# A change to a kernel

A Trainium2 kernel in raw Bass. Each change is traced through the code before it is run; then its result is given, and at the end why.

## The inputs

From the reference program:

~~~python
kernel_name = 'mk_macaron_d1_jaxref_r8_7b8864'
_drawn_inputs = setup_inputs
def setup_inputs(seed: int=0):
    np.random.seed(seed)
    _w = jnp.asarray
    def _L0_attn_setup():
        import jax, jax.numpy as jnp
        import numpy as np
        B, S, E, H, G = (2, 256, 256, 16, 4)
        D = E // H
        key = jax.random.key(seed)
        ks = jax.random.split(key, 7)
        scale = 1.0 / np.sqrt(E)
        x = jax.random.normal(ks[0], (B, S, E), dtype=jnp.float32)
        Wq = jax.random.normal(ks[1], (H, E, D), dtype=jnp.float32) * scale
        bq = jax.random.normal(ks[2], (H, D), dtype=jnp.float32) * 0.02
        Wk = jax.random.normal(ks[3], (G, E, D), dtype=jnp.float32) * scale
        bk = jax.random.normal(ks[4], (G, D), dtype=jnp.float32) * 0.02
        Wv = jax.random.normal(ks[5], (G, E, D), dtype=jnp.float32) * scale
        bv = jax.random.normal(ks[6], (G, D), dtype=jnp.float32) * 0.02
        return {'x': x, 'Wq': Wq, 'bq': bq, 'Wk': Wk, 'bk': bk, 'Wv': Wv, 'bv': bv}
    _L0_attn_in = _L0_attn_setup()
    def _L0_ffn_setup():
        import jax, jax.numpy as jnp
        import numpy as np
        H, I, E = (256, 512, 8)
        B, S = (2, 256)
        key = jax.random.key(seed)
        ks = jax.random.split(key, 5)
        scale = 0.02
        return {'hidden_states': jax.random.normal(ks[0], (B, S, H), dtype=jnp.float32), 'router_w': jax.random.normal(ks[1], (H, E), dtype=jnp.float32) * scale, 'gate_w': jax.random.normal(ks[2], (E, H, I), dtype=jnp.float32) * scale, 'up_w': jax.random.normal(ks[3], (E, H, I), dtype=jnp.float32) * scale, 'down_w': jax.random.normal(ks[4], (E, I, H), dtype=jnp.float32) * scale}
    _L0_ffn_in = _L0_ffn_setup()
    _d = {'L0_attn_x': _L0_attn_in['x'], 'L0_attn_Wq': _L0_attn_in['Wq'], 'L0_attn_bq': _L0_attn_in['bq'], 'L0_attn_Wk': _L0_attn_in['Wk'], 'L0_attn_bk': _L0_attn_in['bk'], 'L0_attn_Wv': _L0_attn_in['Wv'], 'L0_attn_bv': _L0_attn_in['bv'], 'L0_ffn_router_w': _L0_ffn_in['router_w'], 'L0_ffn_gate_w': _L0_ffn_in['gate_w'], 'L0_ffn_up_w': _L0_ffn_in['up_w'], 'L0_ffn_down_w': _L0_ffn_in['down_w']}
    _x0 = _d['L0_attn_x']
    _d['L0_attn_x'] = jax.random.normal(jax.random.fold_in(jax.random.key(seed), 1), (8, 256, 256), dtype=_x0.dtype)
    del _x0
    return _d
def setup_inputs(seed=0):
    import zlib
    import numpy as np
    out = dict(_drawn_inputs(seed))
    spreads = {}
    factors = {'L0_attn_bq': 8.0,
     'L0_attn_bk': 8.0,
     'L0_ffn_router_w': 4.376,
     'L0_ffn_gate_w': 4.08,
     'L0_ffn_up_w': 4.045,
     'L0_ffn_down_w': 4.043}
    for name, (base, spread) in spreads.items():
        noise = np.random.default_rng([zlib.crc32(name.encode()), seed]).standard_normal(out[name].shape)
        drawn = base * np.exp(spread * noise) if base else spread * noise
        out[name] = jnp.asarray(drawn.astype(out[name].dtype))
    for name, factor in factors.items():
        out[name] = (out[name] * factor).astype(out[name].dtype)
    return out
~~~

## The kernel

This version passes the check below. Parts that the changes do not touch are left out, as marked.

~~~python
from contextlib import ExitStack, nullcontext
import concourse.bass as bass
import numpy as np
from concourse import mybir
F32 = mybir.dt.float32
BF16 = mybir.dt.bfloat16
I32 = mybir.dt.int32
ALU = mybir.AluOpType
ACT = mybir.ActivationFunctionType
AX = mybir.AxisListType
P = 128
B, S, H = 8, 256, 256
T = B * S
NT = T // P
C = H // P
TB = S // P
NE, I = 8, 512
IC = I // P
NS = NT + NE - 1
WE = 3 * C * I
NH, NG, D = 16, 4, 16
HG = NH // NG
PAD = 2 * T
EPS = 1e-5
RSQRT_MAGIC = float(0x5F3759DF)
NEG = -1e30
Q_PART = (0, 0, 0, 2, 1, 1)
K_PART = (2, 1, 0, 0, 0, 1)
# ... lines 29 to 34 stand in the diff
CONST_N = sum(CONST.values())
CONSTB = {"identb": P, "before": P, "ones": P, "iota": P, "mask": HG * P}
CONSTB_AT = dict(zip(CONSTB, np.cumsum([0] + list(CONSTB.values())[:-1]).tolist()))
CONSTB_N = sum(CONSTB.values())
def split_partitions(a, n):
    (row, p), *cols = a.ap
    return bass.AP(a.tensor, a.offset, [[row * (p // n), n], [row, p // n], [1, int(np.prod([c for _, c in cols]))]])
def constants():
    p = np.arange(P)
    f = np.zeros((P, CONST_N), np.float32)
    b = np.zeros((P, CONSTB_N), np.float32)
    def put(a, at, name, v):
        v = np.asarray(v, np.float32).reshape(-1, np.asarray(v).shape[-1])
        a[:, at[name]:at[name] + v.shape[1]] = v
    put(f, CONST_AT, "ident", np.eye(P))
    put(f, CONST_AT, "c128", np.arange(NS + 1)[None] * P)
    put(f, CONST_AT, "desc", NE - np.arange(NE)[None])
    put(f, CONST_AT, "lower", (np.arange(NE)[None, :] < np.arange(NE)[:, None]).reshape(1, -1))
    put(f, CONST_AT, "jrow", np.arange(NS)[None])
    toks = np.zeros((P, NT, 2))
# ... lines 55 to 57 left out
    put(b, CONSTB_AT, "identb", np.eye(P))
# ... lines 59 to 61 left out
    put(b, CONSTB_AT, "mask", np.tile(np.where(p[None, :] > p[:, None], NEG, 0.0), (1, HG)))
    return f, b
def macaron(nc, x, wq, bq, wk, bk, wv, bv, router, gate, up, down, constf, constb, zrow,
            out):
    with ExitStack() as ctx:
        def sb(name, shape, dt=F32):
            return ctx.enter_context(nc.sbuf_tensor(name, shape, dt))
# ... lines 69 to 78 left out
        xn = sb("xn", [P, 2, TB, H])
        xnT = sb("xnT", [P, 2, C, S])
        xnr = sb("xnr", [P, TB, H])
        xnrT = sb("xnrT", [P, C, S])
        wr = sb("wr", [P, C, NE])
        wq_s = sb("wq_s", [P, C, NH * D])
        wk_s = sb("wk_s", [P, C, NG * D])
        wv_s = sb("wv_s", [P, C, NG * D])
        bq_s = sb("bq_s", [P, 2])
        bk_s = sb("bk_s", [NG * D, 1])
        bv_s = sb("bv_s", [P, NG * D])
# ... lines 90 to 94 left out
        hv = sb("hv", [P, NT], I32)
        rs = sb("rs", [P, NT], I32)
        nw = sb("nw", [P, NT])
        lg = sb("lg", [P, NT, NE])
        sg = sb("sg", [P, NT, NE])
        mx = sb("mx", [P, NT])
        eq = sb("eq", [P, NT, NE])
        pm = sb("pm", [P, NT])
        oh = sb("oh", [P, NT, NE], BF16)
        tot = sb("tot", [P, NE])
        tgt = sb("tgt", [P, NE, NT])
        ntl = sb("ntl", [P, NE])
        lw = sb("lw", [P, NE, NE])
        bt = sb("bt", [P, 3, NE])
        rk = sb("rk", [P, NT, NE])
        pos = sb("pos", [P, NT])
        eg = sb("eg", [1, NS, NE])
        ef = sb("ef", [1, 2, NS])
        eoff = sb("eoff", [1, NS + 1], I32)
# ... lines 114 to 120 stand in the diff
        R1 = sb("R1", [P, NT, P], BF16)
        J5 = sb("J5", [P, NT, 5, NS], BF16)
        sl = sb("sl", [P, 5, NS])
        tf = sb("tf", [P, 2, NS])
        sidx = sb("sidx", [P, NS], I32)
        gidx = sb("gidx", [P, NS], I32)
        mp2 = sb("mp2", [P, 2, NS])
        area = sb("area", [P, QB * (NH + NG) * S // 2])
        xn0 = area[:, 0:NT * H].rearrange("p (t f) -> p t f", t=NT)
        lgT = area[0:NE, NT * H:NT * H + T]
        def part(at, *shape):
            n = int(np.prod(shape))
            names = "abc"[:len(shape)]
            v = area[:, at:at + n]
            if len(shape) > 1:
                v = v.rearrange(f"p ({' '.join(names)}) -> p {' '.join(names)}",
                                **dict(zip(names, shape)))
            return v, at + n
        xg, used = part(0, XG, 2 * H)
        xT, used = part(used, 2, C, P)
        sil, used = part(used, 2, I)
        hh, used = part(used, 2, I)
        hT, used = part(used, 2, IC, P)
# ... lines 144 to 153 stand in the diff
        V = sb("V", [P, VB, TB, NG, 2 * D])
        mxa = sb("mxa", [P, 2, TB, NH])
        nmx = sb("nmx", [P, TB, NH], BF16)
        mT = sb("mT", [NH, S], BF16)
        fin = sb("fin", [1, 2])
        PT = sb("PT", [P, 2, 3 * 512])
        OT = sb("OT", [P, 2, S])
        rc = sb("rc", [P, TB, HG])
        at = sb("at", [P, TB, HG * D])
        bank = [ctx.enter_context(nc.psum_tensor(f"bank{i}", [P, 512], F32)) for i in range(8)]
        bankm = bank[6][:, 0:P].bitcast(BF16)
        def cst(name):
            return cf[:, CONST_AT[name]:CONST_AT[name] + CONST[name]]
        def cstb(name):
            return cb[:, CONSTB_AT[name]:CONSTB_AT[name] + CONSTB[name]]
        ident, identb = cst("ident"), cstb("identb")
        rsf = rs[:].bitcast(F32)
        s_x = [sem(f"s_x{b}") for b in range(B)]
        s_cst = sem("s_cst")
# ... lines 173 to 175 left out
        s_const = sem("s_const")
        dve = sem("dve")
        pool = sem("pool")
        s_st = [sem(f"s_st{k}") for k in range(3)]
        s_rs = [sem(f"s_rs{k}") for k in range(3)]
        s_xn = [sem(f"s_xn{k}") for k in range(3)]
        s_xp = [sem(f"s_xp{k}") for k in range(3)]
        s_xs = [sem(f"s_xs{k}") for k in range(3)]
# ... lines 184 to 213 left out
        a_q32 = sem("a_q32")
        a_k32 = sem("a_k32")
        a_v = sem("a_v")
        a_qh = sem("a_qh")
        a_qr = sem("a_qr")
        a_qm = sem("a_qm")
        a_ql = sem("a_ql")
        a_qs = [sem(f"a_qs{i}") for i in range(QB)]
        a_a = sem("a_a")
        a_am = sem("a_am")
        a_nm = sem("a_nm")
        a_mp = sem("a_mp")
        a_ms = sem("a_ms")
        a_mq = [sem(f"a_mq{i}") for i in range(QB)]
        a_st = sem("a_st")
        a_e = sem("a_e")
        a_pm = sem("a_pm")
        a_o = sem("a_o")
        a_os = sem("a_os")
        a_ot = sem("a_ot")
# ... lines 234 to 240 stand in the diff
        def ln_sums(k, t, seen):
            if t % TB == 0:
                nc.vector.wait_ge((s_x, s_x2)[k][t // TB], 16)
            nc.vector.bn_stats(bn[:, t, :], xt[:, t, :]).then_inc(dve, 1)
            seen[0] += 1
        def ln_stats(k, i, seen):
            t0, t1 = tiles(k, i)
            nc.vector.wait_ge(dve, seen[0])
            for t in range(t0, t1):
                nc.vector.bn_aggr(mv[:, t, :], bn[:, t, :]).then_inc(dve, 1)
            seen[0] += t1 - t0
            nc.vector.wait_ge(dve, seen[0])
            link(nc.vector.tensor_scalar(ve[:, t0:t1], mv[:, t0:t1, 1], EPS, None, ALU.add), seen)
            link(nc.vector.tensor_scalar(hv[:, t0:t1], ve[:, t0:t1].bitcast(I32), 1, None,
                                         ALU.arith_shift_right), seen)
            nc.vector.tensor_scalar(rs[:, t0:t1], hv[:, t0:t1], -1.0, RSQRT_MAGIC,
                                    ALU.mult, ALU.add).then_inc(s_st[k], 1)
        def link(ins, seen):
            seen[0] += 1
# ... lines 260 to 268 left out
        def newton(v, r, n, done, seen):
# ... lines 270 to 276 left out
            last.then_inc(done, 1)
        def newton_dve(v, r, n, done, seen, k=0, beside=()):
# ... lines 279 to 295 left out
            last.then_inc(done, 1)
        def ln_newton(k, i, seen):
            t0, t1 = tiles(k, i)
            v, r, n = ve[:, t0:t1], rsf[:, t0:t1], nw[:, t0:t1]
            (nc.gpsimd if i else nc.vector).wait_ge(s_st[k], i + 1)
            if i:
                newton(v, r, n, s_rs[k], seen)
            else:
                newton_dve(v, r, n, s_rs[k], seen, k, range(*tiles(k, 1)))
        def of_round(a, b):
            a = a.rearrange("p (b t) -> p b t", t=TB)
# ... lines 307 to 310 left out
        def round_tiles(b):
            return ([TB * (b - 1) + i for i in range(TB)] if b >= 1 else []) + \
                   ([TB * (b + 5) + i for i in range(TB)] if b + 5 < B else [])
        def round_stats_next(b, seen):
            nc.vector.wait_ge(s_x2[b + 5], 16)
            for t in range(TB * (b + 5), TB * (b + 6)):
                mark(nc.vector.bn_stats(bn[:, t, :], xt[:, t, :]), seen)
        def round_stats_done(b, seen):
            nc.vector.wait_ge(a_x3, NG * b)
            for t in range(TB * (b - 1), TB * b):
                mark(nc.vector.bn_stats(bn[:, t, :], xt[:, t, :]), seen)
        def round_aggr(b, seen):
            nc.vector.wait_ge(dve, seen[0])
            for t in round_tiles(b):
                mark(nc.vector.bn_aggr(mv[:, t, :], bn[:, t, :]), seen)
        def round_eps(b, seen):
            nc.vector.wait_ge(dve, seen[0])
            mark(nc.vector.tensor_scalar(of_round(ve[:], b), of_round(mv[:, :, 1], b), EPS, None, ALU.add), seen)
        def round_half(b, seen):
            nc.vector.wait_ge(dve, seen[0])
            mark(nc.vector.tensor_scalar(of_round(hv[:], b), of_round(ve[:].bitcast(I32), b), 1, None,
                                         ALU.arith_shift_right), seen)
        def round_guess(b, seen):
            nc.vector.wait_ge(dve, seen[0])
            nc.vector.tensor_scalar(of_round(rs[:], b), of_round(hv[:], b), -1.0, RSQRT_MAGIC,
                                    ALU.mult, ALU.add).then_inc(s_st[2], 1)
        def round_newton(b, seen):
            eng, steps = (nc.vector, newton_dve) if b == B else (nc.gpsimd, newton)
# ... lines 339 to 350 stand in the diff
            for i in which:
                t = TB * b + i
                eng.tensor_scalar(dst[:, i, :], xt[:, t, :], mv[:, t, 0:1], rsf[:, t:t + 1],
                                        ALU.subtract, ALU.mult).then_inc(s_xn[k], 1)
        def ln_transpose(k, b, ps):
            src = (xn0[:, TB * b:TB * b + TB], xn[:, b % 2], xnr[:])[k]
            nc.tensor.wait_ge(s_xn[k], TB * (b + 1))
            o = ps[:].rearrange("p (c s) -> p c s", c=C)
            for i in range(TB):
                for c in range(C):
                    last = nc.tensor.transpose(o[:, c, i * P:(i + 1) * P],
                                               src[:, i, c * P:(c + 1) * P], ident)
            last.then_inc(s_xp[k], 1)
        def ln_evacuate(k, b, ps):
            nc.scalar.wait_ge(s_xp[k], b + 1)
            dst = xnT[:, b % 2] if k < 2 else xnrT[:]
            nc.scalar.copy(dst, ps[:].rearrange("p (c s) -> p c s", c=C)).then_inc(s_xs[k], 1)
        def logits(b, ps):
            src = xnrT[:]
            nc.tensor.wait_ge(s_xs[2], b + 1)
            for i in range(TB):
# ... lines 372 to 375 left out
        def logits_rows(b):
            nc.tensor.wait_ge(s_xs[0], b + 1)
            if b >= 2:
                nc.tensor.wait_ge(s_lt, b - 1)
            for c in range(C):
                last = nc.tensor.matmul(bank[4 + b % 2][0:NE, 0:S], wr[:, c, :], xnT[:, b % 2, c, :],
                                        start=(c == 0), stop=(c == C - 1))
            last.then_inc(s_lr, 1)
        def logits_rows_copy(b):
            nc.scalar.wait_ge(s_lr, b + 1)
            nc.scalar.copy(lgT[:, S * b:S * b + S], bank[4 + b % 2][0:NE, 0:S]).then_inc(s_lt, 1)
# ... lines 387 to 392 left out
        def logits_copy(b, ps):
            nc.vector.wait_ge(s_lp[1], b + 1)
            nc.vector.tensor_copy(lg[:, TB * b:TB * b + TB, :],
                                  ps[:, 0:TB * NE].rearrange("p (t e) -> p t e", e=NE)).then_inc(s_ls[1], 1)
        def rows_written(eng, l):
            eng.wait_ge(s_row[l], 16 * (l + 1) * B)
        def write_rows(eng, l, b):
            k = 2 * l
            src = xn0[:, TB * b:TB * b + TB] if k == 0 else xnr[:]
            dst = (lnrows, rows)[l][S * b:S * b + S, :].rearrange("(t p) f -> p t f", p=P)
            eng.wait_ge(s_xn[k], TB * (b + 1))
            if l == 1:
                eng.dma_start(dst[:, :, 0:H], xt[:, TB * b:TB * b + TB, :]).then_inc(s_row[l], 16)
            eng.dma_start(dst[:, :, l * H:l * H + H], src).then_inc(s_row[l], 16)
        def slot_values(eng, l, t):
            h = NT // 2
            return eng.tensor_tensor(J5[:, t:t + h], J[:, t:t + h, :].unsqueeze(2).to_broadcast([P, h, 5, NS]),
                                     vals[:, t:t + h, :].unsqueeze(3).to_broadcast([P, h, 5, NS]), ALU.mult)
# ... lines 411 to 414 left out
        def route_dve(l, seen):
# ... lines 416 to 427 left out
            link(v.tensor_tensor(mr[:], mx[:], mh[:, :, 0], ALU.subtract), seen)
# ... lines 429 to 432 left out
            v.tensor_tensor(vals[:, :, 4], mr[:], mh[:, :, 1], ALU.subtract).then_inc(s_va[l], 1)
# ... lines 434 to 458 left out
            v.tensor_tensor(J[:], jt[:].unsqueeze(2).to_broadcast([P, NT, NS]),
                            cst("jrow").unsqueeze(1).to_broadcast([P, NT, NS]),
                            ALU.is_equal).then_inc(s_jj[l], 1)
            h = NT // 2
            for t in (0, h):
                v.tensor_tensor(R1[:, t:t + h, :], cstb("iota").unsqueeze(1).to_broadcast([P, h, P]),
# ... lines 465 to 468 left out
            link(v.tensor_tensor(eg[:], bt[0:1, 1, :].unsqueeze(1).to_broadcast([1, NS, NE]),
                                 cst("jrow")[0:1, :].unsqueeze(2).to_broadcast([1, NS, NE]), ALU.is_le), seen)
# ... lines 471 to 474 left out
            v.tensor_copy(eoff[:, 0:NS], ef[:, 1, :]).then_inc(s_ix[l], 1)
            v.tensor_copy(eoff[:, NS:NS + 1], bt[0:1, 1, NE - 1:NE]).then_inc(s_ix[l], 1)
            v.wait_ge(s_sl[l], 1)
            link(v.tensor_copy(sl[:], bank[5][:, 0:5 * NS].rearrange("p (k j) -> p k j", k=5)), seen)
# ... lines 479 to 488 left out
        def route_pe(l):
# ... lines 490 to 492 left out
            pe.matmul(bank[4][:, 0:P], cstb("before"), o2, start=True, stop=False)
            for s in range(1, NT):
                pe.matmul(bank[4][:, s * NE:P], cstb("ones"), o2[:, 0:P - s * NE],
                          start=False, stop=(s == NT - 1))
            for t in range(NT):
                last = pe.matmul(bank[4][:, P:P + NE], cstb("ones"), oh[:, t, :],
                                 start=(t == 0), stop=(t == NT - 1))
            last.then_inc(s_rk[l], 1)
            for t in range(NT):
# ... lines 502 to 506 left out
                last = pe.matmul(bank[5][:, 0:5 * NS], R1[:, t, :],
                                 J5[:, t].rearrange("p k j -> p (k j)"), start=(t == 0), stop=(t == NT - 1))
            last.then_inc(s_sl[l], 1)
        def tiles_used(eng, l):
            eng.wait_ge(s_ix[l], 4)
            return eng.value_load(eoff[0:1, NS:NS + 1], min_val=NT, max_val=NS)
        def if_tile(eng, used, j):
            return nullcontext() if j < NT else eng.If(used > j)
        def ffn_steps(eng, used, step, last_step):
            for j in range(NS):
                if j > NT - 1:
                    with eng.If(used == j):
                        last_step(j)
                with if_tile(eng, used, j):
                    step(j)
            with eng.If(used == NS):
                last_step(NS)
        def gather_from(table, dst, j, done):
            nc.gpsimd.indirect_dma_start(
                dst, None, table, bass.IndirectOffsetOnAxis(ap=gidx[:, bass.ds(j, 1)], axis=0)).then_inc(done, 16)
# ... lines 527 to 537 left out
        def scattered(used, l):
            p = nc.gpsimd
            for j in range(NT - OB, NS):
# ... lines 541 to 544 left out
        def ffn_pool(l):
# ... lines 546 to 554 left out
            for j in range(1, NS + 1):
# ... lines 556 to 559 left out
                if n < NS:
# ... lines 561 to 589 left out
        def ffn_gate_up(l, j, off):
# ... lines 591 to 595 left out
            for m, done in ((0, f_gp), (1, f_up)):
# ... lines 597 to 600 left out
                last.then_inc(done[l], 1)
# ... lines 602 to 611 left out
        def ffn_pe(l):
# ... lines 613 to 617 left out
            def step(j):
# ... lines 619 to 624 left out
                else:
                    ffn_transpose_hidden(l, j - 1)
                    if j + 1 < NS:
                        ffn_transpose(l, j + 1)
                ffn_gate_up(l, j, offs[j])
                for n in ([j + 1] if j + 1 < NT else []) + ([j + NS - NT + 1] if NT <= j + NS - NT + 1 < NS
# ... lines 631 to 642 left out
        def ffn_act(l):
            a = nc.scalar
            def copy_hidden(n):
# ... lines 646 to 648 left out
                a.copy(hT[:, n % 2], bank[4][:].rearrange("p (i s) -> p i s", i=IC)).then_inc(f_hs[l], 1)
# ... lines 650 to 657 left out
        def ffn_dve(l):
# ... lines 659 to 673 left out
            def step(j):
                if j == 0:
                    copy_tile(0)
                if j + 1 < NS:
# ... lines 678 to 686 left out
        def a_proj_q(b, ps=bank[7]):
            pe = nc.tensor
            pe.wait_ge(s_xs[1], b + 1)
            for m in range(2):
                for c in range(C):
                    last = pe.matmul(ps[:, m * S:(m + 1) * S], wq_s[:, c, m * P:(m + 1) * P],
                                     xnT[:, b % 2, c, :], start=(c == 0), stop=(c == C - 1))
            last.then_inc(a_q, 1)
        def a_proj_kv(b, ps=bank[6]):
            pe = nc.tensor
            for c in range(C):
                pe.matmul(ps[0:NG * D, 0:S], wk_s[:, c, :], xnT[:, b % 2, c, :],
                          start=(c == 0), stop=(c == C - 1))
            for i in range(TB):
                for c in range(C):
                    last = pe.matmul(ps[:, S + i * NG * D:S + (i + 1) * NG * D],
                                     xnT[:, b % 2, c, i * P:(i + 1) * P], wv_s[:, c, :],
                                     start=(c == 0), stop=(c == C - 1))
            last.then_inc(a_kv, 1)
        def a_split_act(b, ps=bank[7]):
            a = nc.scalar
            a.wait_ge(a_q, b + 1)
            if b >= 1:
                a.wait_ge(a_qr, 2 * b)
            for m in range(2):
                last = a.activation(q32[:, m, :], ps[:, m * S:(m + 1) * S], ACT.Identity,
                                    bias=bq_s[:, m:m + 1])
# ... lines 714 to 765 stand in the diff
            use = b // QB
            return 16 * (len(Q_PART) + len(K_PART)) * (use + 1) + 16 * use
        def a_max_row(sp, b):
            r = b % QB
            sp.wait_ge(a_ms, b + 1)
            sp.dma_start(Qs[KROWS:KROWS + 1, r].rearrange("o h s -> o (h s)"), mT[:]).then_inc(a_mq[r], 16)
        def a_max_pe(m, u):
            pe = nc.tensor
            b, g = divmod(m, NG)
            r = b % QB
            if g == 0 and u == 0:
                pe.wait_ge(a_qs[r], stacks_written(b))
            n = 3 * m + u
            if n >= 2:
                pe.wait_ge(a_am, n - 1)
            o = bank[3 + n % 2]
            if u == 0:
                for h in range(HG):
                    pe.matmul(o[:, h * P:(h + 1) * P], Qs[:, r, HG * g + h, 0:P],
                              Ks[:, r, g, 0:P], start=(h == 0), stop=False)
                last = pe.matmul(o[:], identb, cstb("mask"), start=False, stop=True)
            else:
                for h in range(2):
                    pe.matmul(o[:, h * S:(h + 1) * S], Qs[:, r, HG * g + 2 * (u - 1) + h, P:S],
                              Ks[:, r, g, :], start=(h == 0), stop=False)
                last = pe.matmul(o[:].rearrange("p (h k) -> p h k", h=2)[:, :, P:S], identb,
                                 cstb("mask")[:, 0:2 * P].rearrange("p (h k) -> p h k", h=2),
# ... lines 793 to 813 left out
        def a_neg_pe(b):
            pe = nc.tensor
            pe.wait_ge(a_nm, b + 1)
            for i in range(TB):
                last = pe.transpose(bankm[0:NH, i * P:(i + 1) * P], nmx[:, i, :], identb)
            last.then_inc(a_mp, 1)
        def a_neg_copy(b):
            v = nc.vector
            v.wait_ge(a_mp, b + 1)
            if b >= 1:
                v.wait_ge(a_mq[(b - 1) % QB], 16 * ((b - 1) // QB + 1))
            v.tensor_copy(mT[:], bankm[0:NH, 0:S]).then_inc(a_ms, 1)
        def a_scores(n, u):
            pe = nc.tensor
            b, g = divmod(n, NG)
            r = b % QB
            if g == 0 and u == 0:
                pe.wait_ge(a_mq[r], 16 * (b // QB + 1))
# ... lines 832 to 837 left out
            else:
                rhs = Qs[:, r, HG * g:HG * g + HG, P:S]
# ... lines 840 to 842 left out
        def a_exp(n, u):
# ... lines 844 to 847 left out
            a.activation(PT[:, n % 2, u * 512:(u + 1) * 512], bank[u][:], ACT.Exp,
                         scale=D ** -0.5).then_inc(a_e, 1)
# ... lines 850 to 856 left out
        def a_values(n):
# ... lines 858 to 860 left out
            pe.wait_ge(a_v, b + 1)
            if n >= 1:
                pe.wait_ge(a_os, n)
            c0 = (n % 2) * S
            for h in range(HG):
                pe.matmul(bank[5][32 * h:32 * h + 32, c0:c0 + S], V[:, b % VB, 0, g, :],
                          PT[:, n % 2, h * S:(h + 1) * S], start=True, stop=False, tile_position=(0, 32 * h))
            for h in range(HG):
                last = pe.matmul(bank[5][32 * h:32 * h + 32, c0 + P:c0 + S], V[:, b % VB, 1, g, :],
# ... lines 870 to 872 left out
        def a_values_copy(n):
# ... lines 874 to 877 left out
            a.copy(OT[:, n % 2, :], bank[5][:, (n % 2) * S:(n % 2) * S + S]).then_inc(a_os, 1)
        def a_heads_pe(n):
# ... lines 880 to 883 left out
            for i in range(TB):
                last = pe.transpose(bank[7][:, i * P:(i + 1) * P], OT[:, n % 2, i * P:(i + 1) * P], ident)
            last.then_inc(a_ot, 1)
        heads = bank[7][:, 0:S].rearrange("p (t h d) -> p t h d", t=TB, h=HG)
        def a_heads_sum(n, seen):
            nc.vector.wait_ge(a_ot, n + 1)
            mark(nc.vector.reciprocal(rc[:], heads[:, :, :, D]), seen)
        def a_heads_div(n, seen):
            nc.vector.wait_ge(dve, seen[0])
            mark(nc.vector.tensor_tensor(at[:].rearrange("p t (h d) -> p t h d", h=HG), heads[:, :, :, 0:D],
                                         rc[:].unsqueeze(3).to_broadcast([P, TB, HG, D]), ALU.mult), seen)
        def a_heads_add(n, seen):
            b, g = divmod(n, NG)
            nc.vector.wait_ge(dve, seen[0])
            xs = xt[:, TB * b:TB * b + TB, HG * D * g:HG * D * (g + 1)]
            nc.vector.tensor_tensor(xs, xs, at[:], ALU.add).then_inc(a_x3, 1)
        PRO_T = (bank[6], bank[0], bank[6], bank[6])
        PRO_Q = (bank[7], bank[1], bank[7])
        PRO_KV = (bank[5], bank[2], bank[5])
        @block.sync
        def _(sp):
            for b in range(B):
                sp.dma_start(xt[:, TB * b:TB * b + TB, :],
                             x[S * b:S * b + S, :].rearrange("(t p) f -> p t f", p=P)).then_inc(s_x[b], 16)
            def load_expert(e):
                w = W[:, e * WE:(e + 1) * WE]
                for m, src in enumerate((gate[e], up[e])):
                    sp.dma_start(w[:, m * C * I:(m + 1) * C * I].rearrange("p (c n) -> p c n", c=C),
                                 src.rearrange("(c p) n -> p c n", p=P)).then_inc(s_w[e // EARLY], 16)
                sp.dma_start(w[:, 2 * C * I:].rearrange("p (i n) -> p i n", i=IC),
                             down[e].rearrange("(i p) n -> p i n", p=P)).then_inc(s_w[e // EARLY], 16)
            load_expert(0)
            for b in range(B):
                write_rows(sp, 0, b)
            for e in range(1, EARLY):
                load_expert(e)
            for e in range(EARLY, NE):
                sp.wait_ge(s_pace, 2 * (e - EARLY) + 1)
                load_expert(e)
            for dst, src in ((wq_s[:], wq.rearrange("(c p) e -> p c e", p=P)),
                             (wk_s[:], wk.rearrange("(c p) e -> p c e", p=P)),
                             (wv_s[:], wv.rearrange("(c p) e -> p c e", p=P)),
                             (bq_s[:], bq), (bk_s[:], bk), (bv_s[:], bv)):
                sp.dma_start(dst, src).then_inc(s_aw, 16)
            sp.wait_ge(s_fin[0], 1)
            rows_written(sp, 0)
# ... lines 930 to 938 stand in the diff
                if b + 3 < B:
                    a_stack(sp, b + 3)
        @block.gpsimd
        def _(p):
            seen = [0]
            nc.gpsimd.memset(V[:], 0.0).then_inc(s_const, 1)
            p.wait_ge(s_const, 1)
            nc.gpsimd.memset(V[:, :, :, :, D:D + 1], 1.0).then_inc(s_const, 1)
            p.wait_ge(s_const, 2)
            for i in range(1, len(LN_GROUPS[0])):
                ln_newton(0, i, seen)
            p.wait_ge(s_rs[0], len(LN_GROUPS[0]))
            nc.gpsimd.memset(area[KROWS:P, area_ffn:], 0.0).then_inc(s_const, 1)
            p.wait_ge(s_const, 3)
# ... lines 953 to 962 stand in the diff
                    a_mask(n + 1)
                b, g = divmod(n, NG)
                if g < TB and b + 4 < B:
                    ln_apply(1, b + 4, p, (g,))
                if g == 3:
                    round_newton(b, seen)
            ffn_pool(1)
        @block.scalar
        def _(a):
            for dst, src in ((cf[:], constf), (wr[:], router.rearrange("(c p) e -> p c e", p=P)),
                             (cb[:], constb)):
                a.dma_start(dst, src).then_inc(s_cst, 16)
            for b in range(B):
                if b >= 2:
                    a.wait_ge(s_lr, b - 1)
                ln_evacuate(0, b, bank[6 + b % 2])
                if b >= 1:
                    logits_rows_copy(b - 1)
# ... lines 981 to 994 stand in the diff
                b, g = divmod(n, NG)
                more = n + 1 < NG * B
                prep = b + 3 < B
                if more:
                    a_exp(n + 1, 0)
                if prep and g == 1:
                    a_split_act2(b + 3)
                if prep and g == 2:
                    a_split_act3(b + 3)
                if more:
                    a_exp(n + 1, 1)
                    a_exp(n + 1, 2)
                if g == 2 and b >= 2:
                    ln_evacuate(2, b - 2, bank[6])
                    write_rows(a, 1, b - 2)
                a_values_copy(n)
                if prep and g == 0:
                    a_split_act(b + 3)
                if g == 3 and b + 4 < B:
                    ln_evacuate(1, b + 4, bank[6])
            ln_evacuate(2, B - 2, bank[6])
            write_rows(a, 1, B - 2)
            ln_evacuate(2, B - 1, bank[6])
# ... lines 1018 to 1021 left out
        def _(v):
            seen = [0]
            for t in range(*tiles(0, 0)):
                ln_sums(0, t, seen)
            ln_stats(0, 0, seen)
            ln_newton(0, 0, seen)
            for i in range(1, len(LN_GROUPS[0]) + 1):
                if i < len(LN_GROUPS[0]):
                    ln_stats(0, i, seen)
                for b in range(*LN_GROUPS[0][i - 1]):
                    ln_apply(0, b)
                if i + 1 < len(LN_GROUPS[0]):
                    for t in range(*tiles(0, i + 1)):
                        ln_sums(0, t, seen)
            v.wait_ge(s_lp[0], 1)
            v.tensor_copy(lg[:], bank[4][:, 0:NT * NE].rearrange("p (t e) -> p t e", e=NE)).then_inc(s_ls[0], B)
            v.wait_ge(s_cst, 16 * 3)
            route_dve(0, seen)
            ffn_dve(0)
            for t in range(*tiles(1, 0)):
# ... lines 1042 to 1070 stand in the diff
                more = m < NG * B
                prep = b + 3 < B
                if g == 1 and prep:
                    a_split_dve(b + 3)
                if n >= 2:
                    a_heads_sum(n - 2, seen)
                if more:
                    a_max_dve(m, 0)
                if n >= 2:
                    a_heads_div(n - 2, seen)
                if g == 2 and b >= 1:
                    round_stats_done(b, seen)
                if g == 1 and b + 1 < B:
                    a_neg_copy(b + 1)
                if g == 3 and b >= 2:
                    logits_copy(b - 2, bank[6])
                if n >= 2:
                    a_heads_add(n - 2, seen)
                if more:
                    a_max_dve(m, 1)
                if g == 2:
                    round_aggr(b, seen)
                if g == 1 and prep:
                    a_split_dve2(b + 3)
                if g == 2 and prep:
                    a_split_dve3(b + 3)
# ... lines 1097 to 1106 left out
                if g == 0 and b >= 2:
                    ln_apply(2, b - 2)
                if g == 2:
                    round_guess(b, seen)
            for n in (NG * B - 2, NG * B - 1):
                if n == NG * B - 1:
                    ln_apply(2, B - 2)
# ... lines 1114 to 1122 left out
            logits_copy(B - 2, bank[6])
            ln_apply(2, B - 1)
            logits_copy(B - 1, bank[6])
            route_dve(1, seen)
            ffn_dve(1)
        @block.tensor
        def _(pe):
            pe.wait_ge(s_cst, 16 * 3)
            for b in range(B):
                if b >= 2:
                    pe.wait_ge(s_xs[0], b - 1)
                ln_transpose(0, b, bank[6 + b % 2])
                if b >= 1:
                    logits_rows(b - 1)
            logits_rows(B - 1)
            logits_turn()
            pe.wait_ge(s_ls[0], B)
            route_pe(0)
            pe.wait_ge(s_w[0], 48 * EARLY)
# ... lines 1142 to 1166 stand in the diff
            for u in range(3):
                a_scores(0, u)
            for n in range(NG * B):
                b, g = divmod(n, NG)
                m = n + NG + 3
                if n + 1 < NG * B:
                    a_scores(n + 1, 0)
                if m < NG * B:
                    a_max_pe(m, 0)
                if n + 1 < NG * B:
                    a_scores(n + 1, 1)
                if g == 1:
                    if b >= 3:
                        pe.wait_ge(s_ls[1], b - 2)
                    pe.wait_ge(a_v, min(b + 4, B))
                    pe.wait_ge(a_k32, min(b + 4, B))
                    if b + 1 < B:
                        a_neg_pe(b + 1)
                if g == 2 and b >= 2:
# ... lines 1186 to 1188 left out
                    ln_transpose(2, b - 2, bank[6])
# ... lines 1190 to 1198 left out
                if g == 0 and b + 3 < B:
                    if n >= 2:
                        pe.wait_ge(a_x3, n - 1)
                    a_proj_q(b + 3)
                    a_proj_kv(b + 3)
                if n >= 1:
                    pe.wait_ge(a_q32, min(b + 4, B))
                    a_heads_pe(n - 1)
                if g == 3 and b + 4 < B:
# ... lines 1208 to 1210 left out
                    ln_transpose(1, b + 4, bank[6])
            a_heads_pe(NG * B - 1)
            pe.wait_ge(s_ls[1], B - 2)
            ln_transpose(2, B - 2, bank[6])
            logits(B - 2, bank[6])
            pe.wait_ge(s_ls[1], B - 1)
            ln_transpose(2, B - 1, bank[6])
# ... lines 1218 to 1221 left out
def kernel(**inputs):
# ... lines 1223 to 1228 left out
    wq = a["L0_attn_Wq"].reshape(NH // 2, 2, H, D).transpose(2, 1, 3, 0).reshape(H, -1)
    bq = a["L0_attn_bq"].reshape(NH // 2, 2, D).transpose(1, 2, 0).reshape(2, P)
    arrays = {
# ... lines 1232 to 1235 left out
        "bk": np.ascontiguousarray(a["L0_attn_bk"].T).reshape(NG * D, 1),
        "wv": by_head(a["L0_attn_Wv"]),
        "bv": np.ascontiguousarray(np.broadcast_to(a["L0_attn_bv"].reshape(1, -1), (P, NG * D))),
# ... lines 1239 to 1241 left out
        "zrow": np.zeros((1, NH * S), ml_dtypes.bfloat16),
# ... lines 1243 to 1249 left out
    return r.results[0]["out"].reshape(B, S, H)
~~~

## The check

Each version is built for the chip and then run in the instruction-level simulator with its race detector on. The run must end, and the outputs must be finite and agree with the reference within bounds. A version can fail by a data race, a semaphore race, a deadlock, NaN or inf, wrong values, a read of memory that it has not written, or a refusal by the build. The simulator fills memory that was never written with NaN and refuses most reads of bytes that still belong to an earlier tile.

## Change 1, to the kernel above

~~~diff
--- before.py
+++ after.py
@@ -29,6 +29,7 @@
 KROWS = len(Q_PART) * D
 LATE = 9
 EARLY = NE // 2
+WARM = 12
 XG, OB, QB, VB = 4, 4, 3, 4
 CONST = {"ident": P, "c128": NS + 1, "desc": NE, "lower": NE * NE, "jrow": NS, "toks": NT * 2}
 CONST_AT = dict(zip(CONST, np.cumsum([0] + list(CONST.values())[:-1]).tolist()))
@@ -114,7 +115,7 @@
         ip = sb("ip", [P, 3, NT], I32)
         jt = sb("jt", [P, NT])
         rb = sb("rb", [P, NT], BF16)
-        J = sb("J", [P, NT, NS])
+        J = sb("J", [P, NT, NS], BF16)
         vals = sb("vals", [P, NT, 5])
         mh = sb("mh", [P, NT, 2], BF16)
         mr = sb("mr", [P, NT])
@@ -144,10 +145,11 @@
         ob, area_ffn = part(used, OB, H)
         q32 = sb("q32", [P, 2, S])
         qr = sb("qr", [P, 2, S])
-        qp = sb("qp", [P, 3, 2, S], BF16)
+        qp = sb("qp", [P, 2, 3, 2, S], BF16)
         k32 = sb("k32", [NG * D, S])
         kr = sb("kr", [NG * D, S])
-        kp = sb("kp", [NG * D, 3, S], BF16)
+        kp = J5[0:NG * D].rearrange("p t k j -> p (t k j)")[:, 0:2 * 3 * S].rearrange(
+            "p (r k s) -> p r k s", r=2, k=3)
         half = QB * NH * S // 2
         Qs = area[:, 0:half].bitcast(BF16).rearrange("p (r h s) -> p r h s", r=QB, h=NH)
         Ks = area[:, half:].bitcast(BF16).rearrange("p (r h s) -> p r h s", r=QB, h=NG)
@@ -234,7 +236,7 @@
         a_x3 = sem("a_x3")
         s_fin = [sem(f"s_fin{l}") for l in range(2)]
         block = ctx.enter_context(nc.Block())
-        LN_GROUPS = (((0, 1), (1, 3), (3, 5), (5, B)), ((0, 1), (1, 3), (3, 5)))
+        LN_GROUPS = (((0, 1), (1, 3), (3, 5), (5, B)), ((0, 1), (1, 4), (4, 5)))
         def tiles(k, i):
             b0, b1 = LN_GROUPS[k][i]
             return TB * b0, TB * b1
@@ -339,12 +341,13 @@
             eng.wait_ge(s_st[2], b + 1)
             steps(of_round(ve[:], b), of_round(rsf, b), of_round(nw[:], b), s_rs[2], seen)
         def ln_apply(k, b, eng=nc.vector, which=range(TB)):
-            done, n = ((s_rs[0], 1 + (b >= 1) + (b >= 3) + (b >= 5)), (s_rs[1], 1 + (b >= 1) + (b >= 3)) if b < 5 else (s_rs[2], b - 4),
+            done, n = ((s_rs[0], 1 + (b >= 1) + (b >= 3) + (b >= 5)), (s_rs[1], 1 + (b >= 1) + (b >= 4)) if b < 5 else (s_rs[2], b - 4),
                        (s_rs[2], b + 2))[k]
             eng.wait_ge(done, n)
             dst = (xn0[:, TB * b:TB * b + TB], xn[:, b % 2], xnr[:])[k]
             if k == 1 and b >= 2:
                 eng.wait_ge(s_xp[k], b - 1)
+                eng.wait_ge(s_xn[k], TB * b)
             if k == 2 and b >= 1:
                 eng.wait_ge(s_row[1], 32 * b)
                 eng.wait_ge(s_xp[k], b)
@@ -714,52 +717,54 @@
             last.then_inc(a_q32, 1)
         def a_split_act2(b):
             a = nc.scalar
-            if b >= 1:
-                a.wait_ge(a_qs[(b - 1) % QB], stacks_written(b - 1))
+            if b >= 2:
+                a.wait_ge(a_qs[(b - 2) % QB], stacks_written(b - 2))
             a.wait_ge(a_q32, b + 1)
-            a.copy(qp[:, 0], q32[:]).then_inc(a_qh, 1)
+            a.copy(qp[:, b % 2, 0], q32[:]).then_inc(a_qh, 1)
             a.wait_ge(a_k32, b + 1)
-            a.copy(kp[:, 0], k32[:]).then_inc(a_qh, 1)
+            a.copy(kp[:, b % 2, 0], k32[:]).then_inc(a_qh, 1)
         def a_split_act3(b):
             a = nc.scalar
             a.wait_ge(a_qr, 2 * b + 1)
-            a.copy(qp[:, 1], qr[:]).then_inc(a_qm, 1)
+            a.copy(qp[:, b % 2, 1], qr[:]).then_inc(a_qm, 1)
             a.wait_ge(a_qr, 2 * b + 2)
-            a.copy(kp[:, 1], kr[:]).then_inc(a_qm, 1)
+            a.copy(kp[:, b % 2, 1], kr[:]).then_inc(a_qm, 1)
         def a_split_dve(b, ps=bank[6]):
             v = nc.vector
             v.wait_ge(a_kv, b + 1)
+            if b >= 1:
+                v.wait_ge(a_qr, 2 * b)
             v.tensor_scalar(k32[:], ps[0:NG * D, 0:S], bk_s[:], None, ALU.add).then_inc(a_k32, 1)
             v.tensor_tensor(V[:, b % VB, :, :, 0:D],
                             ps[:, S:S + TB * NG * D].rearrange("p (t g d) -> p t g d", t=TB, g=NG),
                             bv_s[:].rearrange("p (g d) -> p g d", g=NG).unsqueeze(1).to_broadcast([P, TB, NG, D]),
                             ALU.add).then_inc(a_v, 1)
-        def a_split_dve2(b):
-            v = nc.vector
+        def a_split_dve2(b, v=nc.vector):
             v.wait_ge(a_qh, 2 * b + 1)
-            v.tensor_tensor(qr[:], q32[:], qp[:, 0], ALU.subtract).then_inc(a_qr, 1)
+            if b >= 1:
+                v.wait_ge(a_ql, 2 * b)
+            v.tensor_tensor(qr[:], q32[:], qp[:, b % 2, 0], ALU.subtract).then_inc(a_qr, 1)
             v.wait_ge(a_qh, 2 * b + 2)
-            v.tensor_tensor(kr[:], k32[:], kp[:, 0], ALU.subtract).then_inc(a_qr, 1)
-        def a_split_dve3(b):
-            v = nc.vector
+            v.tensor_tensor(kr[:], k32[:], kp[:, b % 2, 0], ALU.subtract).then_inc(a_qr, 1)
+        def a_split_dve3(b, v=nc.vector):
             v.wait_ge(a_qm, 2 * b + 1)
-            v.tensor_tensor(qp[:, 2], qr[:], qp[:, 1], ALU.subtract).then_inc(a_ql, 1)
+            v.tensor_tensor(qp[:, b % 2, 2], qr[:], qp[:, b % 2, 1], ALU.subtract).then_inc(a_ql, 1)
             v.wait_ge(a_qm, 2 * b + 2)
-            v.tensor_tensor(kp[:, 2], kr[:], kp[:, 1], ALU.subtract).then_inc(a_ql, 1)
-        def a_stack(sp, b):
+            v.tensor_tensor(kp[:, b % 2, 2], kr[:], kp[:, b % 2, 1], ALU.subtract).then_inc(a_ql, 1)
+        def a_stack(sp, b, parts=range(3)):
             r = b % QB
-            if b >= QB:
+            if b >= QB and 0 in parts:
                 sp.wait_ge(a_st, 3 * NG * (b - QB + 1))
                 sp.dma_start(Qs[KROWS:KROWS + 1, r], zrow.rearrange("o (h s) -> o h s", h=NH)).then_inc(a_qs[r], 16)
-            for part in range(3):
+            for part in parts:
                 ready = (a_qh, a_qm, a_ql)[part]
                 sp.wait_ge(ready, 2 * b + 1)
-                third = qp[:, part].rearrange("p m s -> p (m s)")
+                third = qp[:, b % 2, part].rearrange("p m s -> p (m s)")
                 for k in [k for k, q in enumerate(Q_PART) if q == part]:
                     sp.dma_start(Qs[k * D:k * D + D, r].rearrange("d h s -> d (h s)"),
                                  third).then_inc(a_qs[r], 16)
                 sp.wait_ge(ready, 2 * b + 2)
-                third = kp[:, part]
+                third = kp[:, b % 2, part]
                 for k in [k for k, q in enumerate(K_PART) if q == part]:
                     sp.dma_start(Ks[k * D:k * D + D, r].rearrange("d g s -> d (g s)"), third).then_inc(a_qs[r], 16)
         def stacks_written(b):
@@ -930,9 +935,11 @@
             for b in range(B):
                 sp.dma_start(xt[:, TB * b:TB * b + TB, :],
                              x2d[S * b:S * b + S, :].rearrange("(t p) f -> p t f", p=P)).then_inc(s_x2[b], 16)
-            for b in range(3):
-                a_stack(sp, b)
+            a_stack(sp, 0)
+            a_stack(sp, 1)
+            a_stack(sp, 2, (0, 1))
             a_max_row(sp, 0)
+            a_stack(sp, 2, (2,))
             for b in range(B):
                 if b + 1 < B:
                     a_max_row(sp, b + 1)
@@ -953,10 +960,15 @@
             nc.gpsimd.memset(Ks[KROWS:KROWS + 1], 1.0).then_inc(s_const, 1)
             p.wait_ge(s_const, 4)
             ffn_pool(0)
-            for i in range(1, len(LN_GROUPS[1])):
-                ln_newton(1, i, seen)
-            p.wait_ge(s_rs[1], len(LN_GROUPS[1]))
             nc.gpsimd.memset(area[KROWS:P, 0:area_ffn], 0.0).then_inc(s_const, 1)
+            p.wait_ge(s_const, 5)
+            ln_newton(1, 1, seen)
+            ln_apply(1, 2, p)
+            a_split_dve2(1, p)
+            a_split_dve3(1, p)
+            a_split_dve2(2, p)
+            a_split_dve3(2, p)
+            ln_newton(1, 2, seen)
             a_mask(0)
             for n in range(NG * B):
                 if n + 1 < NG * B:
@@ -981,14 +993,12 @@
             logits_rows_copy(B - 1)
             route_act(0)
             ffn_act(0)
-            ln_evacuate(1, 0, PRO_T[0])
-            ln_evacuate(1, 1, PRO_T[1])
             for b in range(3):
+                ln_evacuate(1, b, PRO_T[b])
                 a_split_act(b, PRO_Q[b])
                 a_split_act2(b)
-                if b < 2:
-                    ln_evacuate(1, b + 2, PRO_T[b + 2])
                 a_split_act3(b)
+            ln_evacuate(1, 3, PRO_T[3])
             for u in range(3):
                 a_exp(0, u)
             for n in range(NG * B):
@@ -1042,29 +1052,28 @@
                 ln_sums(1, t, seen)
             ln_stats(1, 0, seen)
             ln_newton(1, 0, seen)
+            ln_apply(1, 0)
             ln_stats(1, 1, seen)
-            ln_apply(1, 0)
+            v.wait_ge(s_const, 4)
             for t in range(*tiles(1, 2)):
                 ln_sums(1, t, seen)
+            a_split_dve(0, PRO_KV[0])
+            a_split_dve2(0)
+            ln_apply(1, 1)
+            a_split_dve3(0)
             ln_stats(1, 2, seen)
-            ln_apply(1, 1)
-            v.wait_ge(s_const, 4)
-            for b in range(2):
-                a_split_dve(b, PRO_KV[b])
-                ln_apply(1, b + 2)
-                a_split_dve2(b)
-                a_split_dve3(b)
-            a_split_dve(2, PRO_KV[2])
+            a_split_dve(1, PRO_KV[1])
             for m in range(NG + 3):
                 for u in range(3):
                     a_max_dve(m, u)
                     if m == NG and u == 0:
                         a_neg_copy(0)
                 if m == 1:
-                    a_split_dve2(2)
+                    a_split_dve(2, PRO_KV[2])
+                if m == 2:
+                    ln_apply(1, 3)
                 if m == 3:
                     a_neg_dve(0)
-                    a_split_dve3(2)
             for n in range(NG * B):
                 b, g = divmod(n, NG)
                 m = n + NG + 3
@@ -1142,25 +1151,28 @@
             ffn_pe(0)
             pe.wait_ge(s_aw, 16 * 6)
             pe.wait_ge(s_fin[0], 1)
-            ln_transpose(1, 0, PRO_T[0])
-            ln_transpose(1, 1, PRO_T[1])
-            for b in range(3):
-                if b == 2:
-                    pe.wait_ge(a_q32, 1)
-                    pe.wait_ge(a_v, 1)
-                    pe.wait_ge(a_k32, 1)
+            pe.wait_ge(s_st[1], 1)
+            for i in range(WARM):
+                pe.matmul(bank[3][:], identb, cstb("mask"), start=True, stop=True)
+            for b in range(2):
+                ln_transpose(1, b, PRO_T[b])
                 a_proj_q(b, PRO_Q[b])
                 a_proj_kv(b, PRO_KV[b])
-                if b < 2:
-                    if b == 0:
-                        pe.wait_ge(s_xs[1], 1)
-                    else:
-                        pe.wait_ge(s_xs[1], 3)
-                    ln_transpose(1, b + 2, PRO_T[b + 2])
             pe.wait_ge(s_const, 5)
             for m in range(NG + 3):
                 for u in range(3):
                     a_max_pe(m, u)
+                if m == 0:
+                    ln_transpose(1, 2, PRO_T[2])
+                if m == 1:
+                    pe.wait_ge(a_q32, 1)
+                    pe.wait_ge(a_v, 1)
+                    pe.wait_ge(a_k32, 1)
+                    a_proj_q(2, PRO_Q[2])
+                    a_proj_kv(2, PRO_KV[2])
+                if m == 2:
+                    pe.wait_ge(s_xs[1], 3)
+                    ln_transpose(1, 3, PRO_T[3])
                 if m == NG - 1:
                     pe.wait_ge(s_xs[1], 4)
                     a_neg_pe(0)
~~~

### Trace

1. The hunks in order:
- `WARM = 12` is new.
- `J` becomes BF16 [P,16,23].
- `qp` gets two slots. `kp` becomes a two-slot view of `J5[0:64]`.
- `LN_GROUPS[1]` becomes (0,1),(1,4),(4,5).
- `ln_apply` has a new `s_rs[1]` threshold and a wait on `s_xn[k]`.
- The split functions use slot b%2. `a_split_act2` waits on the stack of b-2. `a_split_dve` gains `a_qr`, and `a_split_dve2` gains `a_ql`. An engine argument is added.
- `a_stack` gains `parts`.
- SP splits stack 2 around `a_max_row(0)`.
- Pool moves the `area` memset earlier and takes apply 2 and splits 1 and 2.
- The ACT, DVE and PE prologues are reordered. PE adds the warm matmuls in bank 3.

2. `J`: the printed writer is `ALU.is_equal`, giving 0 or 1, which BF16 holds exactly. The product with `vals` already went to BF16 `J5`. The numbers do not move.

3. `kp` view: `J5` has 16*5*23 = 1840 elements per partition, and 2*3*256 = 1536 are taken, so it is in bounds. Could layer 0 routing still be reading `J5`? PE reads it before `s_sl[0]`, DVE waits for `s_sl`, and ACT reaches `kp` only after `a_k32`, a later DVE increment. At the end, stack 7's DMAs raise `a_qs[1]`. PE waits for that in `a_max_pe`, and DVE consumes those maxima before `route_dve(1)`. Both ends are ordered.

4. Space: `qp` adds 3072 bytes per partition, `kp` removes 1536 and `J` removes 736. The net is +800 bytes. Some allocations are left out, so no total can be formed.

5. LN groups: group 1 now has tiles 2..7, six instead of four. Who runs `bn_stats` on them? The printed DVE code sums `tiles(1, 0)` and `tiles(1, 2)` only. The middle group goes through `beside=range(*tiles(k, 1))` in `newton_dve`, whose body is left out. The range follows the new group, but whether the body consumes all six is not shown. Thresholds: blocks 1..3 need `s_rs[1]` 2 and block 4 needs 3, matching the groups.

6. `s_xn[1]` has two incrementing engines. DVE applies 0 and 1 (to 4). Pool apply 2 waits `s_rs` 2, `s_xp` 1 and `s_xn` 4, then reaches 6. DVE apply 3 waits `s_xp` 2 and `s_xn` 6, then reaches 8. Pool block 4 waits 8. The added wait gives every threshold a single meaning. Slot 0 is overwritten after transpose 0 and slot 1 after transpose 1.

7. Pool memset: `area[KROWS:P, 0:area_ffn]` used to follow Newton waits, which implied that DVE had finished the FFN. It now follows `ffn_pool(0)` directly. Could PE or DVE still be using partitions 96..127? The function's tail is left out. Printed facts: `scattered(used, l)` exists, outputs leave through `ob`, and SP reloads x2 after `s_fin[0]`. A finished last scatter implies that the last down product, and so the hidden tile, was read. Nothing printed shows a reader after it. The increment is still the fifth of `s_const`, and PE waits for 5 before `a_max_pe`.

8. Splits for b=0 on DVE: PE projects 0, ACT makes `q32` and `qp[:,0,0]`, and DVE makes `k32`, so `a_qh` reaches 2. DVE raises `a_qr` to 2, ACT raises `a_qm` to 2, and DVE raises `a_ql` to 2. ACT then needs `s_xp[1]` 2 to evacuate block 1. DVE ran `ln_apply(1, 1)` before `a_split_dve3(0)`, so it arrives.

9. b=1: ACT waits `a_qr` 2 before rewriting `q32`. DVE waits `a_qr` 2 before rewriting `k32`, and `a_split_dve2(0)` had already seen `a_qh` 2, so ACT's read is covered too. Pool writes `qr` after `a_qh` 3 and `a_ql` 2; the latter follows `a_qm` 2, which closes ACT's reads of `qr` and `kr`. Pool's `a_split_dve3(1)` reads its own `qr` after `a_qm` 3, which depends on `a_qr` 3. That is a completion wait of the kind the Trainium skill's GPSIMD reference asks for when a Pool instruction reads partitions that a different core wrote in the preceding one. All operands are SBUF, so its ban on PSUM is met.

10. b=2: `a_split_act` waits `a_qr` 4 and `a_split_dve` likewise. ACT reuses slot 0 after `a_qs[0]` reaches 16*12 = 192, all of stack 0. Pool raises `a_qr` and `a_ql` to 6. DVE at b=3 waits `a_ql` 6 before it adds more. The handovers of both counters are ordered.

11. Later trips: b=5 reuses slot 1 after stack 3: `stacks_written(3)` = 384+16 = 400, and the DMAs give 192+16+192 = 400. b=7 waits for stack 5 on `a_qs[2]`, 400 again.

12. Deadlock through SP? Before `a_max_row(0)` it needs stack 2 parts 0 and 1, so `a_qm` 6 and `a_qr` 6. Pool needs `a_qh` 6, that is `a_k32` 3 from DVE m==1, which needs PE's `a_proj_kv(2)` at m==1. PE's waits there are the first `a_q32`, `a_v` and `a_k32`, plus `s_xs[1]` 3. Transpose 2 at m==0 depends on Pool apply 2 and stands behind PE's wait for stack 0, and neither needs SP's stack 2 or `a_max_row(0)`. PE m=4..6 needs only stack 1. Part 2 of stack 2 follows the row and is first needed at m=8 in the main loop, n=1. No cycle.

13. Transpose 3: PE issues it after m=2. DVE applies 3 after the maxima of m=2, which PE has already issued. ACT evacuates it after `a_split_act3(2)`, then PE's `s_xs[1]` 4 at m=3 passes. `a_neg_pe(0)` needs `a_neg_dve(0)` at DVE m==3, with no dependence on the later `a_neg_copy`.

14. Banks: bank 6 holds transpose 0, released by `s_xs` 1; then 2, released by 3; then 3, released by 4; then `bankm`. Banks 7 and 5 are reused at m==1 after `a_q32`, `a_v` and `a_k32` reach 1. Max tiles use 3 and 4. Scores take 0, 1 and 2 after ACT's `s_xs` 4 and DVE's later `a_am` and `a_nm` increments, which follow its read of bank 2. Bank 5's read of block 2 precedes DVE's m=2 maxima. No open conflict.

15. Warm matmuls: `identb` and a 512-column mask, both BF16, fill exactly bank 3. `s_st[1]` 1 follows `ffn_dve(0)`, and `s_fin[0]` is also awaited. The first max matmul uses `start=True`, which per the Trainium skill's PSUM page clears the bank's bits and overwrites, so the warm values vanish.

16. Weighing: no printed line produces a fault. The riskiest new access is Pool's write of `qr` in `a_split_dve2(1, p)`, closed by `v.wait_ge(a_ql, 2 * b)`. The remaining risk sits in omitted lines: the six `beside` tiles, the tail of `ffn_pool`, and 800 more bytes. The version is expected to pass.

Verdict before the run: it passes the check (chance of passing: 77 in 100).

### Result

The version passed the check.

## Why change 1 passed

A near version failed with a data race:

~~~text
RaceCondition: Single-core race (core 0)
WRITE(xn) without proper synchronization with prior op READ(xn) which is PE instruction #421, but this WRITE is only synchronized with PE instructions through #420.
Prior Instruction I-6449 :  PE Matmult wait:S[s_xn1]>=4 out=[dt.float32@bank0_set:[[512, 128], [1, 128]]] in=[dt.float32@cf_set:[[279, 128], [1, 128]], dt.float32@xn_set+512:[[1024, 128], [1, 128]]] start_tensor_calc=True stop_tensor_calc=True is_transpose=True tile_size=(128, 128) tile_position=(0, 0) 
[cut]
~~~

From that version to this one:

~~~diff
--- before.py
+++ after.py
@@ -348,4 +348,5 @@
             if k == 1 and b >= 2:
                 eng.wait_ge(s_xp[k], b - 1)
+                eng.wait_ge(s_xn[k], TB * b)
             if k == 2 and b >= 1:
                 eng.wait_ge(s_row[1], 32 * b)
~~~

The fragile spot is the counter `s_xn[1]`, which DVE raises in `ln_apply(1, 0)` and `ln_apply(1, 1)` and Pool now raises in `ln_apply(1, 2, p)`. PE's block 1 transpose waits for 4 and must mean two increments from block 0 plus two from block 1.

Without the new line, Pool needs only `s_rs[1]` 2 and `s_xp[1]` 1. Its two increments could take the count from 2 to 4 before DVE has written slot 1. The near version's message fits this: the read waits `S[s_xn1]>=4`, outputs to bank 0 (`PRO_T[1]`), and starts at `xn_set+512`, which is slot 1.

The message does not print the write. It is likely `ln_apply(1, 1)` on DVE. That engine's last wait on a PE increment was for `a_kv` 1 in `a_split_dve(0, PRO_KV[0])`, raised by the last matmul of `a_proj_kv(0)`, issued just before the transpose. This explains "only synchronized with PE instructions through #420".

`eng.wait_ge(s_xn[k], TB * b)` holds Pool until the count is 4 from DVE alone, then DVE's block 3 until 6 and Pool's block 4 until 8. The rule comes from the code: a threshold on a shared counter orders a reader only if no other increments can meet it. In the earlier kernel, DVE alone made the increments for blocks 0 to 3.

The trace in hindsight. The forecast was right. Step 6 decided it: it found the two incrementing engines and the waits 4, 6 and 8, and said the added wait gives "every threshold a single meaning". It did not spell out the early meeting of PE's wait for 4, and step 16 named the `qr` write and `a_ql` as riskiest, while the near version broke at `s_xn[1]`. 

Steps 4, 5 and 7 left doubts in omitted lines: the space total, the six `beside` tiles and the tail of `ffn_pool`. The build and the checked run raised no fault there; the chip itself was not run.

To carry over. When a producer's work moves to a second engine that increments the same semaphore, check for each waiter whether the new engine's increments can meet its threshold before the write it stands for, and find the wait that excludes this.
